# A change to a kernel

A Trainium2 kernel in raw Bass. Each change is traced through the code before it is run; then its result is given, and at the end why.

## The inputs

The reference program's inputs, by name, type and shape:

~~~text
x: float32 [8, 1024, 512]
ctx_1024: float32 [8, 1024, 512]
g_xattn: float32 [1]
g_ffn: float32 [1]
L0_xattn_w_q: float32 [512, 512]
L0_xattn_w_k: float32 [512, 512]
L0_xattn_w_v: float32 [512, 512]
L0_ffn_W1: float32 [2048, 512]
L0_ffn_b1: float32 [2048]
L0_ffn_W2: float32 [512, 2048]
L0_ffn_b2: float32 [512]
~~~

## The kernel

This version passes the check below. Parts that the changes do not touch are left out, as marked.

~~~python
from contextlib import ExitStack
import math
import concourse.bass as bass
from concourse import mybir
ALU = mybir.AluOpType
ACT = mybir.ActivationFunctionType
AX = mybir.AxisListType
F32 = mybir.dt.float32
F16 = mybir.dt.float16
I32 = mybir.dt.int32
RMAX = bass.bass_isa.ReduceOp.max
RADD = bass.bass_isa.ReduceOp.add
P = 128
HI, LO = 0, 1
PASSES = ((HI, HI), (LO, HI), (HI, LO))
def gated_block(nc, x, ctxT, g_xattn, g_ffn, wqT, wkT, wv, w1T, b1c, w2T, b2, out):
    B, _, DC, S = ctxT.shape
    N, D = x.shape
    FC = b1c.shape[1]
    NT = N // P
    TB = S // P
    BODY = 2 * TB
    TURNS = NT // BODY
    GT = 4
    NG = NT // GT
    EPS = 1e-5
    NEG = -3.0e38
    XN = 2.0 ** 10
    TOP = 2.0 ** 13
    T_DOWN = 2.0 ** -18
    V_DOWN = 2.0 ** -22
    P_UP = 2.0 ** 14
    G_TOP = 2.0 ** 14
    TINY = 2.0 ** -40
# ... lines 35 to 37 left out
    with es:
        def sb(name, shape, dt=F32):
            return es.enter_context(nc.sbuf_tensor(name, shape, dt))
        def ps(name, shape, dt=F32):
            return es.enter_context(nc.psum_tensor(name, shape, dt))
        def sem(name):
            return es.enter_context(nc.semaphore(name))
# ... lines 45 to 49 left out
        v_s = sb("v_s", [P, 2, 2, TB, D], F16)
# ... lines 51 to 57 left out
        w1_s = sb("w1_s", [P, DC, FC * P], F16)
        w2_s = sb("w2_s", [P, FC, D], F16)
        WR = 3
        WCH = 1024
        w_in = sb("w_in", [P, WR, WCH])
        g32 = sb("g32", [P, 2, 4 * P])
        w_neg = g32[:, 1].bitcast(F16)
        b2_row = sb("b2_row", [P, D])
        b1_s = sb("b1_s", [P, FC])
        causal = sb("causal", [P, P])
        bn6 = sb("bn6", [P, 2, 6])
        mv = sb("mv", [P, 2, 2])
        var_s = sb("var_s", [P, 2])
        rstd = sb("rstd", [P, 2])
        minus_half = sb("minus_half", [P, 1])
        negmax = sb("negmax", [P, 2])
        ebias = sb("ebias", [P, 2])
# ... lines 75 to 78 left out
        call = sb("call", [P, 2])
        sc = sb("sc", [P, 40])
        esc = sb("esc", [P, 2])
        fsc = sb("fsc", [P, 2])
        csc = sb("csc", [P, 1])
        wsum = sb("wsum", [P, 16])
        wtot = sb("wtot", [P, 4])
        wqk_in = ctx_s[:, 1, :, :, :].rearrange("p a c s -> p (a c s)").bitcast(F32) \
            .rearrange("p (w c d) -> p w c d", w=2, c=DC)
        prod_in = v_s[:, 1, :, :, :].rearrange("p a t d -> p (a t d)").bitcast(F32) \
            .rearrange("p (w c d) -> p w c d", w=2, c=DC)
        wv32 = prod_in[:, 0]
        x2_in = raw[:, :].rearrange("p (t d) -> p t d", d=D)
# ... lines 92 to 95 left out
        y_out = v_old[:, 4096:8192].bitcast(F32).rearrange("p (t d) -> p t d", d=D)
        s_ps = ps("s_ps", [P, S])
        e_ps = ps("e_ps", [P, S])
        v_ps = ps("v_ps", [P, D])
        t_ps = ps("t_ps", [P, 2, 2 * P])
        o_ps = ps("o_ps", [P, D])
        a_ps = y_ps = [s_ps[:, 0:D], s_ps[:, D:2 * D], e_ps[:, 0:D], e_ps[:, D:2 * D]]
        h_ps = [v_ps[:, :], t_ps[:, :, :].rearrange("p a n -> p (a n)")]
        x_in = [sem(f"x_in{i}") for i in range(8)]
        ctx_in = sem("ctx_in")
        w_qk_in = [sem(f"w_qk_in{c}") for c in range(DC)]
        w_v_in, small_in = sem("w_v_in"), sem("small_in")
        consts = sem("consts")
        a_mm, amax, amax_all = sem("a_mm"), sem("amax"), sem("amax_all")
# ... lines 110 to 121 left out
        v_mm, v_hi, v_split = sem("v_mm"), sem("v_hi"), sem("v_split")
# ... lines 123 to 126 left out
        pv_mm, o_inv, o_scaled, o_done = sem("pv_mm"), sem("o_inv"), sem("o_scaled"), sem("o_done")
        x2_stored = [sem(f"x2_stored{i}") for i in range(8)]
        w_loaded = [sem(f"w_loaded{i}") for i in range(WR)]
        w_summed, w_total, w_total_all, w_thresh = sem("w_summed"), sem("w_total"), sem("w_total_all"), sem("w_thresh")
        w_negs, w_ternary = sem("w_negs"), sem("w_ternary")
        x2_loaded = [sem(f"x2_loaded{i}") for i in range(8)]
        x2_biased = sem("x2_biased")
        h_mm, g_act, g_hi, g_split = sem("h_mm"), sem("g_act"), sem("g_hi"), sem("g_split")
# ... lines 135 to 138 left out
        def col(c, n=1):
            return sc[:, c:c + n]
        C_ALLW, C_AMAX = C_ALLA + 2, C_ALLA + 4
        PRODUCTS = {-5: (0, 1), -4: (2,), -3: (3,)}
        A_SLOT, C_SLOT = -3, -2
        ctx_batches = ctxT
        LN_LEAD, XT_LEAD, T_LEAD = 5, 4, 2
        FIRST_SLOT = -LN_LEAD
        W_PLAN = {NT - 15: "SSS", NT - 14: "SSS", NT - 13: "SSS", NT - 12: "SS", NT - 11: "TS", NT - 10: "TS",
                  NT - 9: "TS", NT - 8: "TS", NT - 7: "TS", NT - 6: "TT", NT - 5: "TT", NT - 4: "TT", NT - 3: "TT",
                  NT - 2: "TT", NT - 1: "T"}
        TOTAL_SLOTS = {NT - 12: 0, NT - 6: 1}
        FIRST_SPLITS = {-2: (0,), -1: (1, 2), 0: (3,)}
        CTX_SPLITS = {5: (0,), 6: (1, 2), 7: (3,)}
        def ctx_step(s):
            return s % TB
        W_CHUNKS = [(src, dst, k) for src, dst in ((w1T, w1_s), (w2T, w2_s)) for k in range(DC * FC * P // WCH)]
        NW = len(W_CHUNKS)
        W_STEPS = []
        for at, kinds in W_PLAN.items():
            for kind in kinds:
                W_STEPS.append((at, kind, sum(k == kind for _, k, _ in W_STEPS)))
        def w_turn(t, kind):
            return [(m, n) for m, (at, k, n) in enumerate(W_STEPS) if at == t and k == kind]
        def w_dst(n):
            _, dst, k = W_CHUNKS[n]
            return dst[:, :, :].rearrange("p a n -> p (a n)")[:, k * WCH:(k + 1) * WCH]
        PV0 = 2
        def p_turned_by(it, s):
            return it * (BODY // 2) * 32 + (s // 2 + 2) * 32
        def turned_before(it, s):
            return it * BODY * 16 + 16 * ((s + LN_LEAD) - (s + LN_LEAD) % 2)
        LN_STEPS = (2, 4, 7, 10)
        block = es.enter_context(nc.Block())
        @block.sync
        def _(sp):
            def load_x(tile):
                sp.dma_start(x_ring[:, tile], x_tiles[tile]).then_inc(x_in[tile], 16)
            load_x(0)
# ... lines 178 to 186 left out
            def load_ctx(batch):
                sp.wait_ge(ctx_split, 4 * batch)
                sp.dma_start(raw[:, :], ctx_batches[batch].rearrange("p c s -> p (c s)")).then_inc(ctx_in, 16)
            def load_weights(m):
                if m >= WR:
                    _, kind, n = W_STEPS[m - WR]
                    sp.wait_ge(w_summed if kind == "S" else w_ternary, n + 1)
                src, _, k = W_CHUNKS[W_STEPS[m][2]]
                sp.dma_start(w_in[:, m % WR], src[:, k * WCH:(k + 1) * WCH]).then_inc(w_loaded[m % WR], 16)
            def load_x2(tile, u):
                sp.dma_start(x2_in[:, u], out_tiles[tile]).then_inc(x2_loaded[u], 16)
            def turn(k, r, dst):
                sp.wait_ge(xn_lo, k + 1)
                sp.sem_inc(turn_issued, 1)
                for a in (HI, LO):
                    sp.dma_start_transpose(dst[:, a], xn_s[:, r, a]).then_inc(x_turned[r], 16)
            def turn_row(it, s, last=False):
                t = it * BODY + s
                k = t + XT_LEAD
                if last and k >= NT:
                    turn(k, s % 2, yT[:, 0, :, :, (k - NT) * P:(k - NT + 1) * P])
                    return
                if s + XT_LEAD >= 4:
                    sp.wait_ge(t_mm, k - 2)
                    sp.sem_inc(turn_free, 1)
                pr, q = ((s + XT_LEAD) // 2) % 2, (s + XT_LEAD) % 2
                turn(k, s % 2, xnT[:, pr, :, :, q * P:(q + 1) * P])
            def turn_p(it, s):
                r, w = s % 2, s % TB + 1
                sp.wait_ge(p_split, it * BODY + s + 1)
                sp.sem_inc(p_turn_issued, 1)
                sp.wait_ge(pv_mm, it * BODY + s - 1 + PV0)
                sp.sem_inc(p_turn_issued, 1)
                for a in (HI, LO):
                    sp.dma_start_transpose(pT[:, r, a, 0:w], p_s[:, r, a, 0:w * P]).then_inc(p_turned[r], 16)
            def slot(it, s, last=False):
                t = it * BODY + s
                if not last or t + XT_LEAD < NT + GT:
                    turn_row(it, s, last)
                if not last or t + 6 < NT:
                    sp.wait_ge(x2_stored[(s + 6) % 8], it * (BODY // 8) * 16 + ((s - 2) // 8 + 2) * 16)
                    sp.dma_start(x_ring[:, (s + 6) % 8], x_tiles[t + 6]).then_inc(x_in[(s + 6) % 8], 16)
                if not last or t < NT:
                    turn_p(it, s)
                if last:
                    for m, (at, _, _) in enumerate(W_STEPS):
                        if at == t:
                            load_weights(m)
                sp.wait_ge(o_done, t)
                sp.dma_start(out_tiles[t - 1], x_ring[:, (s - 1) % 8]).then_inc(x2_stored[(s - 1) % 8], 16)
                if s % TB == 7 and (not last or t + 9 < NT):
                    load_ctx(it * 2 + s // TB + 2)
            for i in range(8):
                sp.sem_inc(x2_stored[i], 16)
            for i in range(4):
                sp.sem_inc(y_stored[i], 16)
            for r in range(2):
                sp.sem_inc(p_turned[r], 32)
            sp.sem_inc(pv_mm, PV0)
            sp.sem_inc(y_done, GT)
            for s in range(-XT_LEAD, 1):
                turn_row(0, s)
            turn_p(0, 0)
            load_ctx(1)
            with sp.Fori(0, TURNS - 1) as it:
                for s in range(1, BODY + 1):
                    slot(it, s)
            for s in range(1, BODY + 1):
                slot(TURNS - 1, s, last=True)
                if s == BODY - 6:
                    sp.wait_ge(ctx_split, 4 * B)
                    for i in range(4):
                        sp.wait_ge(x2_stored[i], 2 * 16)
                        load_x2(i, i)
            for i in range(8):
                sp.wait_ge(x2_stored[i], 16 * (NT // 8 + 1))
            def group(it, gg, last=False):
                g = it * 2 + gg
                if not last or g + 1 < NG:
                    sp.wait_ge(y_done, (g + 1) * GT)
                    for i in range(GT):
                        load_x2(g * GT + GT + i, ((gg + 1) % 2) * GT + i)
                    sp.wait_ge(h_mm, g * FC + 1)
                    sp.sem_inc(turn_free, 1)
                    for i in range(GT):
                        turn(NT + GT + g * GT + i, i % 2, yT[:, (gg + 1) % 2, :, :, i * P:(i + 1) * P])
                for i in range(GT):
                    sp.wait_ge(y_done, (g + 1) * GT + i + 1)
                    sp.dma_start(out_tiles[g * GT + i], y_out[:, i]).then_inc(y_stored[i], 16)
# ... lines 276 to 280 left out
            for i in range(4):
                sp.wait_ge(y_stored[i], 16 * (NG + 1))
        @block.gpsimd
        def _(pool):
            g = nc.gpsimd
            g.memset(causal[:, :], 0.0).then_inc(consts, 1)
            g.memset(minus_half[:, :], -0.5).then_inc(consts, 1)
            pool.wait_ge(consts, 2)
            g.affine_select(out=causal[:, :], in_=causal[:, :], compare_op=ALU.is_ge, fill=NEG, base=0,
                            pattern=[[-1, P]], channel_multiplier=1).then_inc(consts, 1)
            pool.wait_ge(small_in, 64)
            def norm(it, s, ctx_batch=None):
                k = it * BODY + s + LN_LEAD
                r = (s + LN_LEAD) % 2
                pool.wait_ge(ln_var, k + 1)
                g.tensor_tensor(rstd[:, r:r + 1], var_s[:, r:r + 1], minus_half[:, :], ALU.pow).then_inc(ln_rstd, 1)
                pool.wait_ge(xn_hi, k + 1)
                if ctx_batch is not None:
                    pool.wait_ge(ctx_max, ctx_batch + 1)
                if s + LN_LEAD >= 2:
                    pool.wait_ge(x_turned[r], turned_before(it, s))
                g.tensor_tensor(xn_s[:, r, LO], xn32[:, r], xn_s[:, r, HI], ALU.subtract).then_inc(xn_lo, 1)
            def slot(it, s, last=False):
                t = it * BODY + s
                reduce_ctx = s > 0 and ctx_step(s) == 3 and (not last or t + TB < NT)
                if not last or t + LN_LEAD < NT + GT:
                    norm(it, s, it * 2 + s // TB + 1 if reduce_ctx else None)
                if last and t + LN_LEAD >= NT and t + LN_LEAD < NT + GT:
                    add_bias(t + LN_LEAD - NT, t + LN_LEAD - NT)
                if reduce_ctx:
                    g.partition_all_reduce(call[:, :], cmax[:, :], P, RMAX).then_inc(ctx_max_all, 1)
                if last and t in TOTAL_SLOTS:
                    w = TOTAL_SLOTS[t]
                    pool.wait_ge(w_total, w + 1)
                    g.partition_all_reduce(wtot[:, 2 + w:3 + w], wtot[:, w:w + 1], P, RADD).then_inc(w_total_all, 1)
            def add_bias(tile, u):
                pool.wait_ge(xn_ready, NT + tile + 1)
                g.tensor_tensor(x2_in[:, u], x2_in[:, u], b2_row[:, :], ALU.add).then_inc(x2_biased, 1)
            for s in range(FIRST_SLOT, 1):
                slot(0, s)
                if s == C_SLOT:
                    pool.wait_ge(ctx_max, 1)
                    g.partition_all_reduce(call[:, :], cmax[:, :], P, RMAX).then_inc(ctx_max_all, 1)
                if s == A_SLOT:
                    pool.wait_ge(wmax, 2)
                    g.partition_all_reduce(sc[:, C_ALLW:C_ALLW + 2], sc[:, C_WMAX:C_WMAX + 2], P,
                                           RMAX).then_inc(wmax_all, 1)
                    pool.wait_ge(amax, 1)
                    g.partition_all_reduce(sc[:, C_ALLA:C_ALLA + 2], sc[:, C_AMAX:C_AMAX + 2], P,
                                           RMAX).then_inc(amax_all, 1)
# ... lines 331 to 333 left out
            for s in range(1, BODY + 1):
                slot(TURNS - 1, s, last=True)
            def group(it, gg):
                for i in range(GT):
                    tile = it * 2 * GT + gg * GT + GT + i
                    r = i % 2
                    pool.wait_ge(ln_var, NT + tile + 1)
                    g.tensor_tensor(rstd[:, r:r + 1], var_s[:, r:r + 1], minus_half[:, :], ALU.pow).then_inc(ln_rstd, 1)
                    pool.wait_ge(xn_hi, NT + tile + 1)
                    pool.wait_ge(x_turned[r], 16 * (NT + tile - i % 2))
                    g.tensor_tensor(xn_s[:, r, LO], xn32[:, r], xn_s[:, r, HI], ALU.subtract).then_inc(xn_lo, 1)
                    add_bias(tile, ((gg + 1) % 2) * GT + i)
            with pool.Fori(0, NG // 2 - 1) as it:
# ... lines 347 to 350 left out
        def _(act):
            a = nc.scalar
            act.dma_start(col(C_G0), g_xattn.partition_broadcast(P)).then_inc(small_in, 16)
            act.dma_start(col(C_G1), g_ffn.partition_broadcast(P)).then_inc(small_in, 16)
            act.dma_start(b1_s[:, :], b1c).then_inc(small_in, 16)
# ... lines 356 to 359 left out
            def ctx_upper(batch, par, q):
                act.wait_ge(ctx_scaled, batch + 1)
                cols = slice(q * 2 * P, (q + 1) * 2 * P)
                a.activation(ctx_s[:, par, HI, :, cols], raw4[:, :, cols], ACT.Copy,
                             scale=csc[:, :]).then_inc(ctx_hi, 1)
            def softmax(it, s):
                t = it * BODY + s
                w = (s % TB + 1) * P
                r = s % 2
                act.wait_ge(s_bias, t + 1)
                act.wait_ge(p_split, t)
                a.activation(p32[:, 0:w], s_ps[:, 0:w], ACT.Exp, bias=ebias[:, r:r + 1],
                             scale=esc[:, (s // TB) % 2:(s // TB) % 2 + 1],
                             accum_out=rowsum[:, r:r + 1]).then_inc(p_exp, 1)
                act.wait_ge(p_exp, t + 1)
                act.wait_ge(p_turned[r], p_turned_by(it, s) - 32)
                a.activation(p_s[:, r, HI, 0:w], p32[:, 0:w], ACT.Copy, scale=P_UP).then_inc(p_hi, 1)
            def sum_weight(m, n):
                act.wait_ge(w_loaded[m % WR], 16 * (m // WR + 1))
                a.activation(w_dst(n), w_in[:, m % WR], ACT.Abs, accum_out=wsum[:, n:n + 1]).then_inc(w_summed, 1)
            def slot(it, s, last=False):
                t = it * BODY + s
                if s >= 0 and (not last or t < NT):
                    softmax(it, s)
                if s >= -T_LEAD and (not last or t < NT - T_LEAD):
                    pr, h = ((s + T_LEAD) // 2) % 2, s % 2
                    act.wait_ge(t_mm, t + T_LEAD + 1)
                    a.activation(tT[:, pr, HI, 2 * h:2 * h + 2], t_ps[:, :, :], ACT.Copy,
                                 scale=T_DOWN).then_inc(t_hi, 1)
                if not last or t + LN_LEAD < NT + GT:
                    k = t + LN_LEAD
                    r = (s + LN_LEAD) % 2
                    act.wait_ge(xn_ready, k + 1)
                    if s + LN_LEAD >= 2:
                        act.wait_ge(x_turned[r], turned_before(it, s))
                    a.activation(xn_s[:, r, HI], xn32[:, r], ACT.Copy).then_inc(xn_hi, 1)
                if s > 0 and (not last or t + TB < NT):
                    for q in CTX_SPLITS.get(ctx_step(s), ()):
                        ctx_upper(it * 2 + s // TB + 1, (s // TB + 1) % 2, q)
                if s >= -1 and (not last or t + 1 < NT):
                    j, par = (s + 1) % TB, ((s + 1) // TB) % 2
                    act.wait_ge(v_mm, t + 2)
                    a.activation(v_s[:, par, HI, j], v_ps[:, :], ACT.Copy, scale=V_DOWN).then_inc(v_hi, 1)
                for m, n in w_turn(t, "S") if last else ():
                    sum_weight(m, n)
            for s in range(FIRST_SLOT, 1):
                slot(0, s)
                if s == A_SLOT:
                    act.wait_ge(wv_scaled, 1)
                    a.activation(wv_s[:, HI], wv32, ACT.Copy, scale=col(C_SW)).then_inc(wv_hi, 1)
                    act.wait_ge(a_scaled, 1)
                    for m in range(DC):
                        a.activation(a_s[:, HI, m], a_ps[m], ACT.Copy, scale=col(C_SA)).then_inc(a_hi, 1)
                for q in FIRST_SPLITS.get(s, ()):
                    ctx_upper(0, 0, q)
# ... lines 415 to 417 left out
            for s in range(1, BODY + 1):
                slot(TURNS - 1, s, last=True)
            def hidden(F, f):
                act.wait_ge(h_mm, F + 1)
                if f >= 2:
                    act.wait_ge(g_split, F - 1)
                a.activation(g32[:, f % 2], h_ps[f % 2], ACT.Gelu, bias=b1_s[:, f % FC:f % FC + 1],
                             scale=1.0 / XN).then_inc(g_act, 1)
                act.wait_ge(g_act, F + 1)
                a.activation(g_s[:, f % 4, HI], g32[:, f % 2], ACT.Copy, scale=col(C_SG)).then_inc(g_hi, 1)
            def group(it, gg, last=False):
                for f in range(FC):
                    F = it * 2 * FC + gg * FC + f
                    if not last or F + 2 < NG * FC:
                        hidden(F + 2, f + 2)
                    if f in LN_STEPS and (not last or F + FC < NG * FC):
                        i = LN_STEPS.index(f)
                        k = NT + GT + (it * 2 + gg) * GT + i
                        act.wait_ge(xn_ready, k + 1)
                        act.wait_ge(x_turned[i % 2], 16 * (k - i % 2))
                        a.activation(xn_s[:, i % 2, HI], xn32[:, i % 2], ACT.Copy).then_inc(xn_hi, 1)
            hidden(0, 0)
            hidden(1, 1)
            with act.Fori(0, NG // 2 - 1) as it:
                group(it, 0)
                group(it, 1)
            group(NG // 2 - 1, 0, last=True)
            group(NG // 2 - 1, 1, last=True)
        @block.vector
        def _(dve):
            v = nc.vector
            links = [0]
            def linked(ins):
                links[0] += 1
                ins.then_inc(link, 1)
                dve.wait_ge(link, links[0])
            def power_scale(mx, pw, scale, top):
                linked(v.tensor_scalar(mx, mx, TINY, None, ALU.max))
                linked(v.tensor_scalar(pw.bitcast(I32), mx.bitcast(I32), 0x7F800000, None, ALU.bitwise_and))
                linked(v.reciprocal(scale, pw))
                linked(v.tensor_scalar(scale, scale, top, None, ALU.mult))
            raw4 = raw[:, :].rearrange("p (c s) -> p c s", c=DC)
            def ctx_lower(batch, par, q):
                dve.wait_ge(ctx_hi, 4 * batch + q + 1)
                cols = slice(q * 2 * P, (q + 1) * 2 * P)
                v.scalar_tensor_tensor(out=ctx_s[:, par, LO, :, cols], in0=raw4[:, :, cols], scalar=csc[:, :],
                                       in1=ctx_s[:, par, HI, :, cols], op0=ALU.mult,
                                       op1=ALU.subtract).then_inc(ctx_split, 1)
            def scale_wv():
                dve.wait_ge(w_v_in, 16)
                v.tensor_reduce(col(C_WMAX), wv32, AX.XY, ALU.max, apply_absolute_value=True).then_inc(wmax, 1)
                dve.wait_ge(small_in, 64)
                v.tensor_reduce(col(C_BMAX), b1_s[:, :], AX.X, ALU.max, apply_absolute_value=True).then_inc(wmax, 1)
                dve.wait_ge(wmax_all, 1)
                linked(v.tensor_scalar(col(C_ALLW + 1), col(C_ALLW + 1), float(D), None, ALU.add))
                power_scale(col(C_ALLW, 2), col(C_PW, 2), col(C_SW, 2), TOP)
                v.tensor_scalar(col(C_SG), col(C_SG), G_TOP / TOP, None, ALU.mult).then_inc(wv_scaled, 1)
                dve.wait_ge(tanh_done, 1)
                linked(v.tensor_scalar(col(C_FW), col(C_PW), col(C_TANH0), 1.0 / (P_UP * V_DOWN * TOP * TOP),
# ... lines 477 to 479 left out
            def wv_lower():
                dve.wait_ge(wv_hi, 1)
                v.scalar_tensor_tensor(out=wv_s[:, LO], in0=wv32, scalar=col(C_SW), in1=wv_s[:, HI],
                                       op0=ALU.mult, op1=ALU.subtract).then_inc(wv_split, 1)
            def ctx_half(h):
                return v.tensor_reduce(cmax[:, h:h + 1], raw[:, h * DC * S // 2:(h + 1) * DC * S // 2], AX.X, ALU.max,
                                       apply_absolute_value=True)
            def scale_first_ctx():
                dve.wait_ge(ctx_max_all, 1)
                linked(v.tensor_tensor(col(C_CM), call[:, 0:1], call[:, 1:2], ALU.max))
                power_scale(col(C_CM), col(C_CP), col(C_CR), TOP)
                v.tensor_copy(csc[:, :], col(C_CR)).then_inc(ctx_scaled, 1)
                dve.wait_ge(ctx_scaled, 1)
                linked(v.tensor_scalar(fsc[:, 0:1], col(C_FW), col(C_CP), None, ALU.mult))
                linked(v.tensor_scalar(esc[:, 0:1], col(C_EA), col(C_CP), None, ALU.mult))
# ... lines 495 to 508 left out
            def ln_variance(k, r):
                v.bn_aggr(mv[:, r], bn6[:, r]).then_inc(aggr_done, 1)
                dve.wait_ge(aggr_done, k + 1)
                v.tensor_scalar(var_s[:, r:r + 1], mv[:, r, 1:2], EPS, XN ** -2, ALU.add, ALU.mult).then_inc(ln_var, 1)
            def ln_rows(k, r, src, free):
                dve.wait_ge(ln_rstd, k + 1)
                if free:
                    dve.wait_ge(xn_lo, k - 1)
                v.tensor_scalar(xn32[:, r], src, mv[:, r, 0:1], rstd[:, r:r + 1], ALU.subtract,
                                ALU.mult).then_inc(xn_ready, 1)
            def ctx_scale(batch, par, nth):
                dve.wait_ge(ctx_max_all, batch + 1)
                def after(ins, n):
                    ins.then_inc(link, 1)
                    dve.wait_ge(link, nth * 4 + links[0] + n)
# ... lines 524 to 532 left out
            def slot(it, s, last=False):
# ... lines 534 to 544 left out
                        src = x2_in[:, k - NT]
                        dve.wait_ge(x2_loaded[k - NT], 16)
                if norm:
                    v.bn_stats(bn6[:, rk], src).then_inc(bn_done, 1)
                if live:
                    if s == 0:
                        dve.wait_ge(consts, 3)
                    dve.wait_ge(s_mm, t + 1)
                    diag = s_ps[:, i * P:(i + 1) * P]
                    v.tensor_tensor(diag, diag, causal[:, :], ALU.add).then_inc(s_masked, 1)
                    dve.wait_ge(s_masked, t + 1)
                    v.tensor_reduce(negmax[:, r:r + 1], s_ps[:, 0:(i + 1) * P], AX.X, ALU.max,
                                    negate=True).then_inc(s_max, 1)
                    dve.wait_ge(s_max, t + 1)
                    if norm:
                        dve.wait_ge(bn_done, k + 1)
                    par = (s // TB) % 2
                    v.tensor_scalar(ebias[:, r:r + 1], negmax[:, r:r + 1], esc[:, par:par + 1], None,
                                    ALU.mult).then_inc(s_bias, 1)
                elif norm:
                    dve.wait_ge(bn_done, k + 1)
                if norm:
                    ln_variance(k, rk)
                if live:
                    dve.wait_ge(p_hi, t + 1)
                    v.scalar_tensor_tensor(out=p_s[:, r, LO, 0:(i + 1) * P], in0=p32[:, 0:(i + 1) * P], scalar=P_UP,
                                           in1=p_s[:, r, HI, 0:(i + 1) * P], op0=ALU.mult,
                                           op1=ALU.subtract).then_inc(p_split, 1)
                if s >= -T_LEAD and (not last or t < NT - T_LEAD):
                    pr, h = ((s + T_LEAD) // 2) % 2, s % 2
                    dve.wait_ge(t_hi, t + T_LEAD + 1)
                    v.scalar_tensor_tensor(out=tT[:, pr, LO, 2 * h:2 * h + 2], in0=t_ps[:, :, :], scalar=T_DOWN,
                                           in1=tT[:, pr, HI, 2 * h:2 * h + 2], op0=ALU.mult,
                                           op1=ALU.subtract).then_inc(t_split, 1)
                if norm:
                    ln_rows(k, rk, src, s + LN_LEAD >= 2)
                for m, n in terns[:1]:
                    ternary(m, n)
                if s >= 1:
                    q = (s - 1) % 2
                    v.reciprocal(rinv[:, q:q + 1], rowsum[:, q:q + 1]).then_inc(o_inv, 1)
                    dve.wait_ge(o_inv, t)
                    par = ((s - 1) // TB) % 2
                    v.tensor_scalar(osc[:, q:q + 1], rinv[:, q:q + 1], fsc[:, par:par + 1], None,
                                    ALU.mult).then_inc(o_scaled, 1)
                    dve.wait_ge(o_scaled, t)
                    dve.wait_ge(pv_mm, t + PV0)
                    v.scalar_tensor_tensor(out=x_ring[:, (s - 1) % 8], in0=o_ps[:, :], scalar=osc[:, q:q + 1],
                                           in1=x_ring[:, (s - 1) % 8], op0=ALU.mult, op1=ALU.add).then_inc(o_done, 1)
                if s >= -1 and (not last or t + 1 < NT):
                    j, par = (s + 1) % TB, ((s + 1) // TB) % 2
                    dve.wait_ge(v_hi, t + 2)
                    v.scalar_tensor_tensor(out=v_s[:, par, LO, j], in0=v_ps[:, :], scalar=V_DOWN,
                                           in1=v_s[:, par, HI, j], op0=ALU.mult,
                                           op1=ALU.subtract).then_inc(v_split, 1)
                if s > 0 and (not last or t + TB < NT):
                    batch, c = it * 2 + s // TB + 1, ctx_step(s)
                    if c in (1, 2):
                        if c == 1:
                            dve.wait_ge(ctx_in, batch * 16 + 16)
                        ins = ctx_half(c - 1)
# ... lines 606 to 610 left out
                        ctx_lower(batch, (s // TB + 1) % 2, q)
                if last and t in TOTAL_SLOTS:
                    w = TOTAL_SLOTS[t]
                    dve.wait_ge(w_summed, (w + 1) * NW // 2)
                    v.tensor_reduce(wtot[:, w:w + 1], wsum[:, w * NW // 2:(w + 1) * NW // 2], AX.X,
                                    ALU.add).then_inc(w_total, 1)
                for m, n in terns[1:]:
                    ternary(m, n)
            def ternary(m, n):
                w = n // (NW // 2)
                th, nth = ((C_TH1, C_NTH1), (C_TH2, C_NTH2))[w]
                if n % (NW // 2) == 0:
                    dve.wait_ge(w_total_all, w + 1)
                    v.tensor_scalar(col(th), wtot[:, 2 + w:3 + w], 0.5 / (D * FC * P), 0.5e-8, ALU.mult,
                                    ALU.max).then_inc(w_thresh, 1)
                    dve.wait_ge(w_thresh, 2 * w + 1)
                    v.tensor_scalar(col(nth), col(th), -1.0, None, ALU.mult).then_inc(w_thresh, 1)
                    dve.wait_ge(w_thresh, 2 * w + 2)
                dve.wait_ge(w_loaded[m % WR], 16 * (m // WR + 1))
                if n:
                    dve.wait_ge(w_ternary, n)
                v.tensor_scalar(w_neg[:, :], w_in[:, m % WR], col(nth), None, ALU.is_lt).then_inc(w_negs, 1)
                dve.wait_ge(w_negs, n + 1)
                v.scalar_tensor_tensor(out=w_dst(n), in0=w_in[:, m % WR], scalar=col(th), in1=w_neg[:, :],
                                       op0=ALU.is_gt, op1=ALU.subtract).then_inc(w_ternary, 1)
            for s in range(FIRST_SLOT, 1):
                slot(0, s)
# ... lines 638 to 651 left out
            for s in range(1, BODY + 1):
                slot(TURNS - 1, s, last=True)
            def hidden(F, f, bn_tile=None):
                if bn_tile is not None:
                    dve.wait_ge(bn_done, bn_tile + 1)
                dve.wait_ge(g_hi, F + 1)
                v.scalar_tensor_tensor(out=g_s[:, f % 4, LO], in0=g32[:, f % 2], scalar=col(C_SG),
                                       in1=g_s[:, f % 4, HI], op0=ALU.mult, op1=ALU.subtract).then_inc(g_split, 1)
            def group(it, gg, last=False):
                g = it * 2 + gg
                for f in range(FC):
                    F = g * FC + f
                    norm = f in LN_STEPS and (not last or F + FC < NG * FC)
                    if norm:
                        i = LN_STEPS.index(f)
                        u = ((gg + 1) % 2) * GT + i
                        k = NT + GT + g * GT + i
                        dve.wait_ge(x2_loaded[u], (it * 16 + 16) if gg == 0 else (it * 16 + 32))
                        v.bn_stats(bn6[:, i % 2], x2_in[:, u]).then_inc(bn_done, 1)
                    if not last or F + 2 < NG * FC:
                        hidden(F + 2, f + 2, k if norm else None)
                    if norm:
                        ln_variance(k, i % 2)
                        ln_rows(k, i % 2, x2_in[:, u], True)
                    if f == FC - 1:
                        for i in range(GT):
                            dve.wait_ge(y_mm, g * GT + i + 1)
                            dve.wait_ge(x2_biased, g * GT + i + 1)
                            dve.wait_ge(y_stored[i], (g + 1) * 16)
                            v.scalar_tensor_tensor(out=y_out[:, i], in0=y_ps[i], scalar=col(C_FG),
                                                   in1=x2_in[:, gg * GT + i], op0=ALU.mult,
                                                   op1=ALU.add).then_inc(y_done, 1)
            hidden(0, 0)
            hidden(1, 1)
# ... lines 686 to 691 left out
        def _(pe):
            mm = nc.tensor.matmul
            def product(c):
                pe.wait_ge(w_qk_in[c], 32)
                for m in range(DC):
                    last_mm = mm(a_ps[m], wqk_in[:, 0, c, m * P:(m + 1) * P], wqk_in[:, 1, c, :],
                                 start=(c == 0), stop=(c == DC - 1))
                    if c == DC - 1 and m % 2:
                        last_mm.then_inc(a_mm, 1)
            def hidden(F, f, g):
                if f % FC == 0:
                    for r in range(2):
                        pe.wait_ge(x_turned[r], 16 * (NT + (g + 1) * GT))
                if f >= 2:
                    pe.wait_ge(g_act, F - 1)
                for a in (HI, LO):
                    for c in range(DC):
                        last_mm = mm(h_ps[f % 2], w1_s[:, c, (f % FC) * P:(f % FC + 1) * P],
                                     yT[:, (f // FC) % 2, a, c, :], start=(a == HI and c == 0),
                                     stop=(a == LO and c == DC - 1))
                last_mm.then_inc(h_mm, 1)
            def slot(it, s, last=False):
                t = it * BODY + s
                i = s % TB
                if s >= 0 and (not last or t < NT):
                    par, pr, q = (s // TB) % 2, (s // 2) % 2, s % 2
                    pe.wait_ge(t_split, t - q + 2)
                    pe.wait_ge(ctx_split, it * 8 + s // TB * 4 + i // 2 + 1)
                    if s >= 1:
                        pe.wait_ge(p_exp, t)
                    w = (i + 1) * P
                    for lo in range(0, w, 512):
                        hi = min(w, lo + 512)
                        for n, (ta, ca) in enumerate(PASSES):
                            for c in range(DC):
                                last_mm = mm(s_ps[:, lo:hi], tT[:, pr, ta, c, q * P:(q + 1) * P],
                                             ctx_s[:, par, ca, c, lo:hi], start=(n == 0 and c == 0),
                                             stop=(n == 2 and c == DC - 1))
                    last_mm.then_inc(s_mm, 1)
                if s >= -T_LEAD and (not last or t < NT - T_LEAD):
                    pr, h = ((s + T_LEAD) // 2) % 2, s % 2
                    for r in range(2):
                        pe.wait_ge(x_turned[r], it * BODY * 16 + (s + T_LEAD - h + 2) * 16)
                    if s == -T_LEAD:
                        pe.wait_ge(a_hi, DC)
                    else:
                        pe.wait_ge(t_split, t + T_LEAD)
                    for dd in range(2):
                        d = 2 * h + dd
                        for n, (xa, aa) in enumerate(PASSES):
                            if s == -T_LEAD and dd == 0 and aa == LO:
                                pe.wait_ge(a_split, DC)
                            for c in range(DC):
                                last_mm = mm(t_ps[:, dd], a_s[:, aa, c, d * P:(d + 1) * P], xnT[:, pr, xa, c, :],
                                             start=(n == 0 and c == 0), stop=(n == 2 and c == DC - 1))
                    last_mm.then_inc(t_mm, 1)
                if last and t == NT:
                    pe.wait_ge(w_ternary, NW)
                    hidden(0, 0, 0)
                    hidden(1, 1, 0)
                if s >= -1 and (not last or t + 1 < NT):
                    j, par = (s + 1) % TB, ((s + 1) // TB) % 2
                    pe.wait_ge(ctx_split, it * 8 + (s + 1) // TB * 4 + j // 2 + 1)
                    if s >= 0:
                        pe.wait_ge(v_split, t + 1)
                    else:
                        pe.wait_ge(wv_split, 1)
                    for n, (ca, va) in enumerate(PASSES):
                        for c in range(DC):
                            last_mm = mm(v_ps[:, :], ctx_s[:, par, ca, c, j * P:(j + 1) * P], wv_s[:, va, c, :],
                                         start=(n == 0 and c == 0), stop=(n == 2 and c == DC - 1))
                    last_mm.then_inc(v_mm, 1)
                if s >= 1:
                    pe.wait_ge(p_turned[(s - 1) % 2], p_turned_by(it, s - 1))
                    pe.wait_ge(v_split, t + 1 if not last or t < NT else NT)
                    if last and t == NT:
                        pe.wait_ge(o_done, NT - 1)
                    jn, par = (s - 1) % TB, ((s - 1) // TB) % 2
                    for n, (pa, va) in enumerate(PASSES):
                        for j in range(jn + 1):
                            last_mm = mm(o_ps[:, :], pT[:, (s - 1) % 2, pa, j], v_s[:, par, va, j],
                                         start=(n == 0 and j == 0), stop=(n == 2 and j == jn))
                    last_mm.then_inc(pv_mm, 1)
            for s in range(FIRST_SLOT, 1):
                slot(0, s)
                for c in PRODUCTS.get(s, ()):
                    product(c)
            with pe.Fori(0, TURNS - 1) as it:
                for s in range(1, BODY + 1):
                    slot(it, s)
            for s in range(1, BODY + 1):
                slot(TURNS - 1, s, last=True)
            def group(it, gg, last=False):
                g = it * 2 + gg
                for f in range(FC):
                    F = g * FC + f
                    if not last or F + 2 < NG * FC:
                        hidden(F + 2, gg * FC + f + 2, g + (f + 2) // FC)
                    pe.wait_ge(g_split, F + 1)
                    for i in range(GT):
                        if f == 0:
                            pe.wait_ge(y_done, g * GT + i + 1)
                        for a in (HI, LO):
                            last_mm = mm(y_ps[i], g_s[:, f % 4, a, i * P:(i + 1) * P], w2_s[:, f, :],
                                         start=(f == 0 and a == HI), stop=(f == FC - 1 and a == LO))
                        if f == FC - 1:
                            last_mm.then_inc(y_mm, 1)
            with pe.Fori(0, NG // 2 - 1) as it:
                group(it, 0)
# ... lines 801 to 803 left out
def kernel(x, ctx_1024, g_xattn, g_ffn, L0_xattn_w_q, L0_xattn_w_k, L0_xattn_w_v, L0_ffn_W1, L0_ffn_b1,
# ... lines 805 to 808 left out
    B, S, D = x.shape
    C = D // P
    def chunks(a):
        return np.ascontiguousarray(a.reshape(a.shape[0] // P, P, -1).transpose(1, 0, 2))
# ... lines 813 to 826 left out
    args = {n: nc.dram_tensor(f"in_{n}", a.shape, mybir.dt.from_np(a.dtype), kind="ExternalInput").ap()
            for n, a in arrays.items()}
    out = nc.dram_tensor("out_y", (B * S, D), F32, kind="ExternalOutput").ap()
# ... lines 830 to 833 left out
~~~

## The check

Each version is built for the chip and then run in the instruction-level simulator with its race detector on. The run must end, and the outputs must be finite and agree with the reference within bounds. A version can fail by a data race, a semaphore race, a deadlock, NaN or inf, wrong values, a read of memory that it has not written, or a refusal by the build. The simulator fills memory that was never written with NaN and refuses most reads of bytes that still belong to an earlier tile. The race detector takes semaphore waits and drains, with what follows from them, as order. Queue order serves between TensorE's matmuls and transposes, except in the row-tile case below; on another engine it does not order a compute instruction's write after an earlier compute instruction's read, whatever the distance. It also counts as data races, when nothing orders them, two engines on one PSUM bank and 32-partition quadrant, reads included; two matmuls from different row tiles of one tiling mode into one bank and quadrant; and two Pool instructions in which different Q7 cores both read or both write the same 16 partitions, the cores being counted from each operand's start partition. A wait on an engine's compute instruction covers its earlier compute instructions. Most reads of SBUF or PSUM bytes last written under another tensor's name are refused, padding included.

## Change 1, to the kernel above

~~~diff
--- before.py
+++ after.py
@@ -9,7 +9,6 @@
 F16 = mybir.dt.float16
 I32 = mybir.dt.int32
 RMAX = bass.bass_isa.ReduceOp.max
-RADD = bass.bass_isa.ReduceOp.add
 P = 128
 HI, LO = 0, 1
 PASSES = ((HI, HI), (LO, HI), (HI, LO))
@@ -65,6 +64,7 @@
         b2_row = sb("b2_row", [P, D])
         b1_s = sb("b1_s", [P, FC])
         causal = sb("causal", [P, P])
+        ones = sb("ones", [P, P])
         bn6 = sb("bn6", [P, 2, 6])
         mv = sb("mv", [P, 2, 2])
         var_s = sb("var_s", [P, 2])
@@ -82,7 +82,7 @@
         fsc = sb("fsc", [P, 2])
         csc = sb("csc", [P, 1])
         wsum = sb("wsum", [P, 16])
-        wtot = sb("wtot", [P, 4])
+        wtot = sb("wtot", [P, 2])
         wqk_in = ctx_s[:, 1, :, :, :].rearrange("p a c s -> p (a c s)").bitcast(F32) \
             .rearrange("p (w c d) -> p w c d", w=2, c=DC)
         prod_in = v_s[:, 1, :, :, :].rearrange("p a t d -> p (a t d)").bitcast(F32) \
@@ -99,8 +99,9 @@
         v_ps = ps("v_ps", [P, D])
         t_ps = ps("t_ps", [P, 2, 2 * P])
         o_ps = ps("o_ps", [P, D])
+        m_ps = ps("m_ps", [P, D])
         a_ps = y_ps = [s_ps[:, 0:D], s_ps[:, D:2 * D], e_ps[:, 0:D], e_ps[:, D:2 * D]]
-        h_ps = [v_ps[:, :], t_ps[:, :, :].rearrange("p a n -> p (a n)")]
+        h_ps = [v_ps[:, :], t_ps[:, :, :].rearrange("p a n -> p (a n)"), m_ps[:, :], o_ps[:, :]]
         x_in = [sem(f"x_in{i}") for i in range(8)]
         ctx_in = sem("ctx_in")
         w_qk_in = [sem(f"w_qk_in{c}") for c in range(DC)]
@@ -144,10 +145,10 @@
         ctx_batches = ctxT
         LN_LEAD, XT_LEAD, T_LEAD = 5, 4, 2
         FIRST_SLOT = -LN_LEAD
-        W_PLAN = {NT - 15: "SSS", NT - 14: "SSS", NT - 13: "SSS", NT - 12: "SS", NT - 11: "TS", NT - 10: "TS",
-                  NT - 9: "TS", NT - 8: "TS", NT - 7: "TS", NT - 6: "TT", NT - 5: "TT", NT - 4: "TT", NT - 3: "TT",
-                  NT - 2: "TT", NT - 1: "T"}
-        TOTAL_SLOTS = {NT - 12: 0, NT - 6: 1}
+        W_PLAN = {NT - 15: "SS", NT - 14: "SSS", NT - 13: "SSS", NT - 12: "TSS", NT - 11: "TSS", NT - 10: "TSS",
+                  NT - 9: "TSS", NT - 8: "T", NT - 7: "T", NT - 6: "T", NT - 5: "T", NT - 4: "TT", NT - 3: "TT",
+                  NT - 2: "TT", NT - 1: "TT"}
+        TOTAL_SLOTS = {NT - 13: 0, NT - 9: 1}
         FIRST_SPLITS = {-2: (0,), -1: (1, 2), 0: (3,)}
         CTX_SPLITS = {5: (0,), 6: (1, 2), 7: (3,)}
         def ctx_step(s):
@@ -164,11 +165,12 @@
             _, dst, k = W_CHUNKS[n]
             return dst[:, :, :].rearrange("p a n -> p (a n)")[:, k * WCH:(k + 1) * WCH]
         PV0 = 2
+        O0 = 1
         def p_turned_by(it, s):
             return it * (BODY // 2) * 32 + (s // 2 + 2) * 32
         def turned_before(it, s):
             return it * BODY * 16 + 16 * ((s + LN_LEAD) - (s + LN_LEAD) % 2)
-        LN_STEPS = (2, 4, 7, 10)
+        LN_STEPS = (1, 3, 6, 9)
         block = es.enter_context(nc.Block())
         @block.sync
         def _(sp):
@@ -230,9 +232,9 @@
                     turn_p(it, s)
                 if last:
                     for m, (at, _, _) in enumerate(W_STEPS):
-                        if at == t:
+                        if at == t + 1:
                             load_weights(m)
-                sp.wait_ge(o_done, t)
+                sp.wait_ge(o_done, t + O0)
                 sp.dma_start(out_tiles[t - 1], x_ring[:, (s - 1) % 8]).then_inc(x2_stored[(s - 1) % 8], 16)
                 if s % TB == 7 and (not last or t + 9 < NT):
                     load_ctx(it * 2 + s // TB + 2)
@@ -243,6 +245,7 @@
             for r in range(2):
                 sp.sem_inc(p_turned[r], 32)
             sp.sem_inc(pv_mm, PV0)
+            sp.sem_inc(o_done, O0)
             sp.sem_inc(y_done, GT)
             for s in range(-XT_LEAD, 1):
                 turn_row(0, s)
@@ -251,6 +254,9 @@
             with sp.Fori(0, TURNS - 1) as it:
                 for s in range(1, BODY + 1):
                     slot(it, s)
+            for m, (at, _, _) in enumerate(W_STEPS):
+                if at == NT - BODY + 1:
+                    load_weights(m)
             for s in range(1, BODY + 1):
                 slot(TURNS - 1, s, last=True)
                 if s == BODY - 6:
@@ -285,7 +291,8 @@
             g = nc.gpsimd
             g.memset(causal[:, :], 0.0).then_inc(consts, 1)
             g.memset(minus_half[:, :], -0.5).then_inc(consts, 1)
-            pool.wait_ge(consts, 2)
+            g.memset(ones[:, :], 1.0).then_inc(consts, 1)
+            pool.wait_ge(consts, 3)
             g.affine_select(out=causal[:, :], in_=causal[:, :], compare_op=ALU.is_ge, fill=NEG, base=0,
                             pattern=[[-1, P]], channel_multiplier=1).then_inc(consts, 1)
             pool.wait_ge(small_in, 64)
@@ -309,10 +316,6 @@
                     add_bias(t + LN_LEAD - NT, t + LN_LEAD - NT)
                 if reduce_ctx:
                     g.partition_all_reduce(call[:, :], cmax[:, :], P, RMAX).then_inc(ctx_max_all, 1)
-                if last and t in TOTAL_SLOTS:
-                    w = TOTAL_SLOTS[t]
-                    pool.wait_ge(w_total, w + 1)
-                    g.partition_all_reduce(wtot[:, 2 + w:3 + w], wtot[:, w:w + 1], P, RADD).then_inc(w_total_all, 1)
             def add_bias(tile, u):
                 pool.wait_ge(xn_ready, NT + tile + 1)
                 g.tensor_tensor(x2_in[:, u], x2_in[:, u], b2_row[:, :], ALU.add).then_inc(x2_biased, 1)
@@ -421,7 +424,7 @@
                 act.wait_ge(h_mm, F + 1)
                 if f >= 2:
                     act.wait_ge(g_split, F - 1)
-                a.activation(g32[:, f % 2], h_ps[f % 2], ACT.Gelu, bias=b1_s[:, f % FC:f % FC + 1],
+                a.activation(g32[:, f % 2], h_ps[f % 4], ACT.Gelu, bias=b1_s[:, f % FC:f % FC + 1],
                              scale=1.0 / XN).then_inc(g_act, 1)
                 act.wait_ge(g_act, F + 1)
                 a.activation(g_s[:, f % 4, HI], g32[:, f % 2], ACT.Copy, scale=col(C_SG)).then_inc(g_hi, 1)
@@ -548,7 +551,7 @@
                     v.bn_stats(bn6[:, rk], src).then_inc(bn_done, 1)
                 if live:
                     if s == 0:
-                        dve.wait_ge(consts, 3)
+                        dve.wait_ge(consts, 4)
                     dve.wait_ge(s_mm, t + 1)
                     diag = s_ps[:, i * P:(i + 1) * P]
                     v.tensor_tensor(diag, diag, causal[:, :], ALU.add).then_inc(s_masked, 1)
@@ -580,6 +583,14 @@
                     ln_rows(k, rk, src, s + LN_LEAD >= 2)
                 for m, n in terns[:1]:
                     ternary(m, n)
+                if s >= -1 and (not last or t + 1 < NT):
+                    j, par = (s + 1) % TB, ((s + 1) // TB) % 2
+                    dve.wait_ge(v_hi, t + 2)
+                    v.scalar_tensor_tensor(out=v_s[:, par, LO, j], in0=v_ps[:, :], scalar=V_DOWN,
+                                           in1=v_s[:, par, HI, j], op0=ALU.mult,
+                                           op1=ALU.subtract).then_inc(v_split, 1)
+                for m, n in terns[1:]:
+                    ternary(m, n)
                 if s >= 1:
                     q = (s - 1) % 2
                     v.reciprocal(rinv[:, q:q + 1], rowsum[:, q:q + 1]).then_inc(o_inv, 1)
@@ -591,12 +602,6 @@
                     dve.wait_ge(pv_mm, t + PV0)
                     v.scalar_tensor_tensor(out=x_ring[:, (s - 1) % 8], in0=o_ps[:, :], scalar=osc[:, q:q + 1],
                                            in1=x_ring[:, (s - 1) % 8], op0=ALU.mult, op1=ALU.add).then_inc(o_done, 1)
-                if s >= -1 and (not last or t + 1 < NT):
-                    j, par = (s + 1) % TB, ((s + 1) // TB) % 2
-                    dve.wait_ge(v_hi, t + 2)
-                    v.scalar_tensor_tensor(out=v_s[:, par, LO, j], in0=v_ps[:, :], scalar=V_DOWN,
-                                           in1=v_s[:, par, HI, j], op0=ALU.mult,
-                                           op1=ALU.subtract).then_inc(v_split, 1)
                 if s > 0 and (not last or t + TB < NT):
                     batch, c = it * 2 + s // TB + 1, ctx_step(s)
                     if c in (1, 2):
@@ -614,14 +619,12 @@
                     dve.wait_ge(w_summed, (w + 1) * NW // 2)
                     v.tensor_reduce(wtot[:, w:w + 1], wsum[:, w * NW // 2:(w + 1) * NW // 2], AX.X,
                                     ALU.add).then_inc(w_total, 1)
-                for m, n in terns[1:]:
-                    ternary(m, n)
             def ternary(m, n):
                 w = n // (NW // 2)
                 th, nth = ((C_TH1, C_NTH1), (C_TH2, C_NTH2))[w]
                 if n % (NW // 2) == 0:
                     dve.wait_ge(w_total_all, w + 1)
-                    v.tensor_scalar(col(th), wtot[:, 2 + w:3 + w], 0.5 / (D * FC * P), 0.5e-8, ALU.mult,
+                    v.tensor_scalar(col(th), m_ps[:, w:w + 1], 0.5 / (D * FC * P), 0.5e-8, ALU.mult,
                                     ALU.max).then_inc(w_thresh, 1)
                     dve.wait_ge(w_thresh, 2 * w + 1)
                     v.tensor_scalar(col(nth), col(th), -1.0, None, ALU.mult).then_inc(w_thresh, 1)
@@ -702,11 +705,11 @@
                 if f % FC == 0:
                     for r in range(2):
                         pe.wait_ge(x_turned[r], 16 * (NT + (g + 1) * GT))
-                if f >= 2:
-                    pe.wait_ge(g_act, F - 1)
+                if f >= 4:
+                    pe.wait_ge(g_act, F - 3)
                 for a in (HI, LO):
                     for c in range(DC):
-                        last_mm = mm(h_ps[f % 2], w1_s[:, c, (f % FC) * P:(f % FC + 1) * P],
+                        last_mm = mm(h_ps[f % 4], w1_s[:, c, (f % FC) * P:(f % FC + 1) * P],
                                      yT[:, (f // FC) % 2, a, c, :], start=(a == HI and c == 0),
                                      stop=(a == LO and c == DC - 1))
                 last_mm.then_inc(h_mm, 1)
@@ -728,6 +731,10 @@
                                              ctx_s[:, par, ca, c, lo:hi], start=(n == 0 and c == 0),
                                              stop=(n == 2 and c == DC - 1))
                     last_mm.then_inc(s_mm, 1)
+                if last and t - 1 in TOTAL_SLOTS:
+                    w = TOTAL_SLOTS[t - 1]
+                    pe.wait_ge(w_total, w + 1)
+                    mm(m_ps[:, w:w + 1], ones[:, :], wtot[:, w:w + 1], start=True, stop=True).then_inc(w_total_all, 1)
                 if s >= -T_LEAD and (not last or t < NT - T_LEAD):
                     pr, h = ((s + T_LEAD) // 2) % 2, s % 2
                     for r in range(2):
@@ -746,9 +753,10 @@
                                              start=(n == 0 and c == 0), stop=(n == 2 and c == DC - 1))
                     last_mm.then_inc(t_mm, 1)
                 if last and t == NT:
-                    pe.wait_ge(w_ternary, NW)
+                    pe.wait_ge(w_ternary, NW // 2)
                     hidden(0, 0, 0)
                     hidden(1, 1, 0)
+                    hidden(2, 2, 0)
                 if s >= -1 and (not last or t + 1 < NT):
                     j, par = (s + 1) % TB, ((s + 1) // TB) % 2
                     pe.wait_ge(ctx_split, it * 8 + (s + 1) // TB * 4 + j // 2 + 1)
@@ -763,9 +771,8 @@
                     last_mm.then_inc(v_mm, 1)
                 if s >= 1:
                     pe.wait_ge(p_turned[(s - 1) % 2], p_turned_by(it, s - 1))
-                    pe.wait_ge(v_split, t + 1 if not last or t < NT else NT)
-                    if last and t == NT:
-                        pe.wait_ge(o_done, NT - 1)
+                    pe.wait_ge(v_split, t)
+                    pe.wait_ge(o_done, t + O0 - 1)
                     jn, par = (s - 1) % TB, ((s - 1) // TB) % 2
                     for n, (pa, va) in enumerate(PASSES):
                         for j in range(jn + 1):
@@ -781,12 +788,14 @@
                     slot(it, s)
             for s in range(1, BODY + 1):
                 slot(TURNS - 1, s, last=True)
+            pe.wait_ge(o_done, NT + O0)
+            pe.wait_ge(w_ternary, NW)
             def group(it, gg, last=False):
                 g = it * 2 + gg
                 for f in range(FC):
                     F = g * FC + f
-                    if not last or F + 2 < NG * FC:
-                        hidden(F + 2, gg * FC + f + 2, g + (f + 2) // FC)
+                    if not last or F + 3 < NG * FC:
+                        hidden(F + 3, gg * FC + f + 3, g + (f + 3) // FC)
                     pe.wait_ge(g_split, F + 1)
                     for i in range(GT):
                         if f == 0:
~~~

### Trace

1. The hunks, in order.
- `RADD` goes; `ones` [P, P] is added; `wtot` shrinks to [P, 2].
- `m_ps` [P, D] is added; `h_ps` becomes four entries: v_ps, t_ps, m_ps, o_ps.
- `W_PLAN` and `TOTAL_SLOTS` are rescheduled; `O0 = 1` is added; `LN_STEPS` becomes (1, 3, 6, 9).
- SP loads weights one slot early, waits `o_done` at t + O0 and adds O0 to `o_done`.
- Pool gains a memset, waits `consts` 3 and loses its RADD reduce. DVE waits `consts` 4.
- ACT `hidden` reads `h_ps[f % 4]`.
- DVE moves the v_s LO split and `terns[1:]` before `o_done`, and reads `m_ps[:, w:w+1]`.
- PE `hidden` uses `f % 4` and g_act F-3. PE does the total by matmul, waits w_ternary NW // 2 before three hiddens, changes the o_ps waits and leads the group by 3.

2. Sizes. The uses of s_ps (two D-wide halves, S = TB*P with TB = 8) fit D = 512, DC = 4, BODY = 16. The plan has 2+3+3+2+2+2+2 = 16 S and 4+4+8 = 16 T, so NW = 16 and FC = 16. PSUM: s_ps 2 banks, e_ps 2, v_ps, t_ps, o_ps, m_ps 1 each, 8 in all. SBUF grows by about 500 bytes per partition. FC % 4 = 0, so ACT's local f and PE's local f choose the same bank for one F.

3. Is `ones` written before PE reads it? Pool's memset is one of consts 1..3, affine_select is the fourth. DVE waits `consts` 4 at s = 0, and PE waits `w_total`, which DVE raises much later. The matmul is fp32 by fp32 into fp32, one column, contracting partitions with ones: a sum on every partition. Closed by `pe.wait_ge(w_total, w + 1)`.

4. Total timing. S0..S7 lie in NT-15..NT-13 and DVE reduces at the end of NT-13 with w_summed 8. PE multiplies in slot NT-12 after s_mm, and T0 is in DVE slot NT-12, after that s_mm. S8..S15 end at NT-9; PE multiplies in NT-8; T8 comes in NT-4. DVE's read of m_ps column 0 (T0) precedes its w_total 2, so the second matmul does not share the bank with it. The second `start=True` clears bits, not data.

5. Weight ring, WR = 3. Steps: m0,1 at NT-15; m2-4; m5-7; m8 = T0, m9, m10 at NT-12; ... m19 = S15 at NT-9; m20-23 = T4-T7; m24-31 = T8-T15. SP slot NT-15 loads m2..m4, where m4 waits S1, in ACT slot NT-15. SP slot NT-12 loads m11 behind T0, DVE slot NT-12. SP slot NT-2 loads m30 behind T11 (NT-3) and m31 behind T12 (NT-2). Each consumer reaches its step without SP's later work, such as the out DMA of that slot, so no cycle shows.

6. o_ps. PE slot t waits `o_done` t: one from SP plus t-1 from DVE, so slot t-1's read is finished. At t = 1 the value 1 can only be SP's, because DVE's first increment needs pv_mm of slot 1. `v_split` at t covers tiles 0..t-1, which pv in slot t reads up to jn. SP's t + 1 covers the DVE write of tile t-1. Closed.

7. h_ps with four banks. `hidden(F)` reuses the bank of F-4. With gg = 0, f = 0 in a later trip, the local index is 3 and `if f >= 4` skips the wait: F = 32·it + 3 reuses 32·it - 1. The last `pe.wait_ge(g_split, F + 1)` of the previous group waited for 32·it, and that split follows g_hi and g_act of 32·it - 1. Closed. hidden(3) in o_ps follows `pe.wait_ge(o_done, NT + O0)`. hidden(2) in m_ps follows T8's read (slot NT-4), since PE slot NT-1 waited o_done NT-1, which is DVE slot NT-2.

8. g_s[f % 4, HI] for F overwrites F-4. ACT has h_mm F+1, and hidden(F) is now issued in the PE step F-3, after the y matmuls of F-4. Matmuls complete in program order as the Trainium skill's TensorE page states, so h_mm covers them. The LN steps end at f = 9 and the turned rows are needed at f = 13. Closed.

9. The weakened wait `pe.wait_ge(w_ternary, NW // 2)`. Are the operands ready? hidden(0..2) read w1_s, written by T0..T7; w2_s waits for NW later. Matrix data is safe. What else hung on the old wait of NW? `w_neg = g32[:, 1].bitcast(F16)`: every ternary writes it with `v.tensor_scalar(w_neg...)` and reads it in the next instruction. ACT's `hidden(1, 1)` writes `g32[:, 1]`, after only `act.wait_ge(h_mm, 2)`; f = 1 skips the g_split wait. g32[:, 1] is 512 fp32, exactly the 1024 fp16 of w_neg.

10. Does some other chain order T14 and T15 before that write? They are in DVE slot NT-1, after p_split, t work and ln_rows.
- PE before hidden(1) in slot NT: w_ternary 8; from slot NT-1, t_split NT, ctx_split, p_exp NT-1, p_turned of tile NT-2, v_split NT-1, and o_done NT-1, which is the DVE end of slot NT-2 (T13 covered). Then x_turned 16·(NT+4).
- x_turned for tile NT+3: SP slot NT-1 `turn` waits xn_lo NT+4; Pool takes that from xn_hi and xn_ready of k = NT+3, DVE slot NT-2. SP earlier waited o_done NT-1 and, for m31, w_ternary 13. None reaches T14.
- ACT slot NT-1 softmax waits s_bias NT, early in DVE slot NT-1, and p_split NT-1. Norm and v work ended in slot NT-2. ACT slot NT has nothing to do.
- The new `pe.wait_ge(w_ternary, NW)` comes after hidden(0), (1), (2), so h_mm 2 does not carry it.

So T14's and T15's write and read of w_neg and ACT's write of g32[:, 1] have no order. In the version before, `pe.wait_ge(w_ternary, NW)` ahead of hidden(0) gave it. The left-out lines of DVE slot could only add waits on DVE, which do not hold ACT behind T15.

11. Forecast. Buffers, counts and banks elsewhere close. The unordered aliasing of w_neg and g32[:, 1] is missing an edge on every schedule, so the race detector should report a data race on SBUF between VectorE and ScalarE at the change into the feed-forward part. Wrong w2 values are only a possible consequence and would come later.

Verdict before the run: it fails with a data race (chance of passing: 5 in 100).

### Result

The version failed with a data race.

~~~text
RaceCondition: Single-core race (core 0)
WRITE(g32) without proper synchronization with prior op READ(g32) which is DVE instruction #1009, but this WRITE is only synchronized with DVE instructions through #1004.
Prior Instruction I-3802 : DVE TensorScalarPtr wait:S[w_negs]>=16 out=[dt.float16@w2_s_set+7168:[[8192, 128], [1, 1024]]] in=[dt.float32@w_in_set+1024:[[3072, 128], [1, 1024]], dt.float32@sc_set+18:[[40, 128], [1, 1]], dt.float16@g32_set+1024:[[2048, 128], [1, 1024]]] op0=AluOpType.is_gt reverse0=False op1=AluOpType.subtract reverse1=False apply_transpose=False is_tensor_scalar_addr=False is_scalar_tensor_tensor=True is_tensor_tensor_scan=False negate_second_output=False  update:S[w_ternary]++1
Current Instruction I-2098 : ACT Activation wait:S[h_mm]>=2 out=[dt.float32@g32_set+512:[[1024, 128], [1, 512]]] in=[dt.float32@t_ps_set:[[512, 128], [1, 512]], dt.float32@b1_s_set+1:[[16, 128], [1, 1]], 0.0009765625, 0] func=ActivationFunctionType.Gelu  update:S[g_act]++1
~~~

## Trying a fix

Steps 9 and 10 found it: DVE #1009, waiting `w_negs` 16, is T15 reading `w_neg`; the ACT Gelu waiting `h_mm` 2 is `hidden(1, 1)`, covered only through #1004. ACT needs `w_ternary` NW there; waiting on ACT keeps the PE's early start.

~~~diff
--- before.py
+++ after.py
@@ -441,4 +441,5 @@
                         a.activation(xn_s[:, i % 2, HI], xn32[:, i % 2], ACT.Copy).then_inc(xn_hi, 1)
             hidden(0, 0)
+            act.wait_ge(w_ternary, NW)
             hidden(1, 1)
             with act.Fori(0, NG // 2 - 1) as it:
~~~

NW is the final count of `w_ternary`, so the wait covers every write and read of `w_neg` before ACT writes `g32[:, 1]`; `hidden(0, 0)` uses the other half. T14 and T15 need no ACT work after `hidden(0, 0)`, so no cycle arises. The remaining risk is a second race hidden in the feed-forward groups, where four banks and new leads apply; the printed waits appear to close it. Chance of passing: 88 in 100.

The patched version passed the check.

The run confirms that the new edge closes the reported race and that the build, the end of the run and the values hold; it was not run on a chip. The patch cures the fault. It gives up the overlap of ACT's second Gelu with ternaries 14 and 15. The same wait on PE ahead of `hidden(1, 1, 0)` would be another place, but it would also hold that PE work; no run tried it.

## Why change 1 failed

The rule that decides the case comes from the Trainium skill's architecture overview: engines run in parallel, and unsynchronised access to the same memory is a real hazard. Before the change, PE's wait for `w_ternary, NW` ahead of `hidden(0, 0, 0)` made `h_mm` 2 imply that all ternaries were done. On a chip. the values of w2_s or g32 could come out wrong when the timing overlaps (not run).

The trace in hindsight. The forecast of the race was right. Step 9 decided it by asking what else hung on the old NW wait, and step 10 showed that no other chain reaches n = 15.

One clause of step 10 does not fit the printed lines: ternaries 14 and 15 run "after p_split, t work and ln_rows". At t = NT-1, `t < NT - T_LEAD` fails, so there is no t work. ACT's and Pool's norm condition, `t + LN_LEAD < NT + GT`, becomes NT+4 < NT+4 and fails too; DVE's own norm condition is left out, but likely agrees. The same step later says that norm work ended in slot NT-2, which fits.

The pass of the patched version bears out, for the simulator, what steps 3 to 8 closed on the total matmul, the weight ring, o_ps and the four hidden banks.

To carry over. When a wait is lowered because the later matmuls need only part of a producer's results, check the producer's scratch as well: a bitcast view such as `w_neg` may share bytes with a buffer that a third engine writes under cover of that same wait.
